# A change to a kernel

A Trainium2 kernel in raw Bass. Each change is traced through the code before it is run; then its result is given, and at the end why.

## The inputs

The reference program's inputs, by name, type and shape:

~~~text
x: int32 [64, 128]
L0_tok_lora_down: float32 [8000, 16]
L0_tok_lora_up: float32 [16, 1024]
L0_attn_A_log: float32 [1024, 16]
L0_attn_D: float32 [1024]
L0_attn_x_proj_w: float32 [64, 1024]
L0_attn_dt_proj_w: float32 [1024, 32]
L0_attn_dt_proj_b: float32 [1024]
L0_ffn_weight: float32 [1024, 1024]
L0_ffn_bias: float32 [1024]
~~~

## The kernel

This version passes the check below. Parts that the changes do not touch are left out, as marked.

~~~python
import concourse.bass as bass
from concourse import mybir
from contextlib import ExitStack
FP32 = mybir.dt.float32
BF16 = mybir.dt.bfloat16
I32 = mybir.dt.int32
U32 = mybir.dt.uint32
ALU = mybir.AluOpType
ACT = mybir.ActivationFunctionType
AX = mybir.AxisListType
P = 128
BATCH, SEQ = 64, 128
VOCAB, RANK = 8000, 16
DIM = 1024
STATE = 16
DTR = 32
XP = DTR + 2 * STATE
KT = DIM // P
GB = 4
GROUPS = BATCH // GB
GT = GB * SEQ
HT = KT // 2
HD = HT * P
STACK = 6 * RANK
UNITS = STATE * 2
# ... lines 26 to 28 left out
MIN_NORMAL = 2.0 ** -6
ROUND = 1.5 * 2.0 ** 20
WEIGHT_PARTS = (0, 1, 2, 0, 1, 0)
W_X = 0
W_Z = W_X + DIM
W_H = W_Z + DIM
W_D = W_H + DIM
W_G = W_D + DIM
W_BC = W_G + RANK
# ... lines 38 to 59 stand in the diff
PLAN_FIRST = slot_plan(0, False, True)
PLAN = [slot_plan(0, True, True), slot_plan(1, True, True)]
PLAN_LAST = slot_plan(1, True, False)
N0 = len(PROLOGUE)
NG = len(PLAN[0]) + len(PLAN[1])
assert N0 % 2 == 0 and NG % 2 == 0 and UNITS % NP == 0 and UNITS % NH == 0 and UNITS % NDA == 0
def static(g, value):
    return isinstance(g, int) and g == value
def slot_at(g, h, kind, arg):
    if static(g, 0) and h == 0:
# ... lines 70 to 73 left out
def slot_no(g, h, kind, arg):
    return g * NG + (N0 - 2 + slot_at(g, h, kind, arg))
def slot_side(g, h, kind, arg):
    return slot_at(g, h, kind, arg) % 2
TAIL = slot_no(GROUPS - 1, 1, "S", UNITS - 1) + 1
def setup_stage(nc, d, s):
    with ExitStack() as ctx:
        sb = lambda name, shape, dt: ctx.enter_context(nc.sbuf_tensor(name, shape, dt))
        pb = lambda name, shape, dt: ctx.enter_context(nc.psum_tensor(name, shape, dt))
        sem = lambda name: ctx.enter_context(nc.semaphore(name))
# ... lines 84 to 94 left out
        part = sb("part", [RANK, 3, W_COLS], BF16)
# ... lines 96 to 100 left out
        ids_in, u_in, a_in, w_in, d_in = (sem(n) for n in ("ids_in", "u_in", "a_in", "w_in", "d_in"))
        ident_ok, zero_ok, uc_ok, uct_done, uct_ok = (sem(n) for n in ("ident_ok", "zero_ok", "uc_ok", "uct_done", "uct_ok"))
        m_done, m_ok, z_done, part_ok, stacked = (sem(n) for n in ("m_done", "m_ok", "z_done", "part_ok", "stacked"))
        a_exp, dve_chain = sem("a_exp"), sem("dve_chain")
        block = ctx.enter_context(nc.Block())
        @block.sync
        def _(sp):
            sp.dma_start(w16[:, W_H:W_H + DIM], d["lora_up"]).then_inc(u_in, 16)
            sp.dma_start(xpw[:, :, :], d["xp_wT"].rearrange("(k p) n -> p k n", p=P)).then_inc(w_in, 16)
            sp.dma_start(dtw[:, :], d["dt_wT"]).then_inc(w_in, 16)
            sp.dma_start(drow[:, :], d["D"].to_broadcast([RANK, DIM])).then_inc(d_in, 16)
            sp.dma_start(s["dtb"][:, :], d["dt_b"]).then_inc(d_in, 16)
            for i in range(3):
                sp.wait_ge(part_ok, i + 1)
                for c, which in enumerate(WEIGHT_PARTS):
                    if which == i:
                        sp.dma_start(s["wst"][c * RANK:(c + 1) * RANK, :], part[:, i, :]).then_inc(stacked, 16)
            sp.wait_ge(stacked, 16 * len(WEIGHT_PARTS))
            sp.wait_ge(d_in, 32)
# ... lines 120 to 132 left out
        def _(pe):
            pe.wait_ge(ident_ok, 1)
            pe.wait_ge(uc_ok, 1)
            for k in range(KT):
                last = nc.tensor.transpose(p_ut[:, k * RANK:(k + 1) * RANK], w16[:, W_X + k * P:W_X + (k + 1) * P],
                                           s["ident"][0:RANK, 0:RANK])
            last.then_inc(uct_done, 1)
# ... lines 140 to 145 left out
            for k in range(KT):
                last = nc.tensor.matmul(p_m[0:DTR, 0:RANK], xpw[:, k, 0:DTR], uct[:, k, :], start=k == 0, stop=k == KT - 1)
            last.then_inc(m_done, 1)
            pe.wait_ge(m_ok, 1)
            for j in range(2):
                last = nc.tensor.matmul(p_z[0:RANK, j * 512:(j + 1) * 512], mdt[:, :], dtw[:, j * 512:(j + 1) * 512],
                                        start=True, stop=True)
            last.then_inc(z_done, 1)
        @block.vector
        def _(dve):
            chain = [0]
            def link(ins):
                chain[0] += 1
                ins.then_inc(dve_chain, 1)
                dve.wait_ge(dve_chain, chain[0])
# ... lines 161 to 163 left out
            nc.vector.tensor_scalar(w16[:, W_X:W_X + DIM], w16[:, W_H:W_H + DIM], usum[:, 1:2], None, ALU.add).then_inc(uc_ok, 1)
            dve.wait_ge(uct_done, 1)
            nc.vector.tensor_copy(uct[:, :, :], p_ut[:, 0:KT * RANK].rearrange("p (k n) -> p k n", k=KT)).then_inc(uct_ok, 1)
# ... lines 167 to 181 left out
            nc.vector.tensor_copy(part[:, 0, :], w16[:, :]).then_inc(part_ok, 1)
            dve.wait_ge(part_ok, 1)
            link(nc.vector.tensor_tensor(rest[:, :], w16[:, :], part[:, 0, :], ALU.subtract))
            nc.vector.tensor_copy(part[:, 1, :], rest[:, :]).then_inc(part_ok, 1)
            dve.wait_ge(part_ok, 2)
            nc.vector.tensor_tensor(part[:, 2, :], rest[:, :], part[:, 1, :], ALU.subtract).then_inc(part_ok, 1)
def scan_stage(nc, d, s):
    with ExitStack() as ctx:
        sb = lambda name, shape, dt: ctx.enter_context(nc.sbuf_tensor(name, shape, dt))
        pb = lambda name, shape, dt: ctx.enter_context(nc.psum_tensor(name, shape, dt))
        sem = lambda name: ctx.enter_context(nc.semaphore(name))
# ... lines 193 to 203 left out
        idcur = sb("idcur", [P, GB], U32)
# ... lines 205 to 207 left out
        wexp = sb("wexp", [P, DIM], FP32)
        wrow = sb("wrow", [1, P], FP32)
        ones = sb("ones1", [1, P], FP32)
        bnext = sb("bnext", [P, GB, STATE], FP32)
        bcur = sb("bcur", [P, GB, STATE], FP32)
# ... lines 213 to 219 stand in the diff
        v = sb("v", [P, 2, GB, HD], FP32)
        da = sb("da", [P, NDA, 2, GT], FP32)
        hs = sb("hs", [P, NH, 2 * GT], FP32)
        ps = sb("ps", [P, NP, 2, GT], FP32)
        h2t = sb("h2t", [P, HT, GT], FP32)
        h2o = sb("h2o", [P, 2, 2, HD], FP32)
        slot = pb("slot", [P, 2, 2 * GT], FP32)
        yp = pb("yp", [P, HT, GT], FP32)
        names = ("da_ready v_ready slot_full slot_read p_ready r_done y_read est_ready gathered z_ready e_ready "
                 "sp_ready dt_ready var_ready bcur_ready h2_stored c_stored h2o_ready zero_ok").split()
        (da_ready, v_ready, slot_full, slot_read, p_ready, r_done, y_read, est_ready, gathered, z_ready, e_ready,
         sp_ready, dt_ready, var_ready, bcur_ready, h2_stored0, c_stored, h2o_ready, zero_ok) = (sem(n) for n in names)
        pool_chain, dve_chain, eg_ok, mhalf_ok, w_in, wmax_col, wmax_row, wmax_one, wmax_bc, ones_ok, wq_ok = (
# ... lines 233 to 239 stand in the diff
        ident, wst = s["ident"], s["wst"]
        CHAIN = 14
        wraw = [ring[:, :, :, :].rearrange("p a b c -> p (a b c)").rearrange("p (k n) -> p k n", n=DIM)
                for ring in (v, ps)]
        def prep_slot(g, h, kind, arg):
            if isinstance(g, int) and g < 0:
                return PROLOGUE.index((kind, arg)), PROLOGUE.index((kind, arg)) % 2
            return slot_no(g, h, kind, arg), slot_side(g, h, kind, arg)
        def jobs(h, u, last):
            got = PREP_AT[h].get(u, [])
            return [] if last and h == 1 else got
        def z_no(g, h, q):
            return q if isinstance(g, int) and g < 0 else g * 4 + (2 + 2 * h + q)
# ... lines 253 to 268 left out
        def _(sp):
            def c_job(g, ahead):
                no, _ = prep_slot(g, 1, "C", 0)
                sp.wait_ge(slot_read, no + 1)
                sp.dma_start(d["c"][bass.ds(ahead, 1), :, :].rearrange("o n t -> (o n) t"),
                             ct[:, :]).then_inc(c_stored, 16)
                sp.wait_ge(c_stored, ahead * 16 + 16)
                for c in range(4):
                    if not (isinstance(g, int) and g < 0):
                        sp.wait_ge(p_ready, unit_no(g, 1, 8 * c + 7) + 1)
                    sp.dma_start(cbc[:, 4 * c:4 * c + 4, :],
                                 d["c"][bass.ds(ahead, 1), 4 * c:4 * c + 4, :].rearrange("o n t -> o (n t)")
                                 .to_broadcast([P, 4 * GT])).then_inc(c_loaded[c], 16)
# ... lines 282 to 288 stand in the diff
                if not (isinstance(g, int) and g == 0):
                    h2_job(g, 0, g - 1, 1)
                h2_job(g, 1, g, 0)
                if not last:
                    c_job(g, g + 1)
            wv = d["ffn_wT"].rearrange("(a k p) n -> a p k n", p=P, a=2)
            for i in range(2):
                sp.dma_start(wraw[i], wv[i]).then_inc(w_in, 16)
            c_job(-1, 0)
            groups(nc.sync, body)
            h2_job(GROUPS, 0, GROUPS - 1, 1)
            for bp in range(2):
                sp.wait_ge(h2_stored[bp], 16 * 2 * GROUPS)
        @block.gpsimd
        def _(pool):
            def ids_job(ahead):
                nc.gpsimd.tensor_copy(idcur[:, :], s["idx"][:, bass.ds(ahead * GB, GB)]).then_inc(pool_chain, 1)
            def gather_job():
                for b in range(GB):
                    nc.gpsimd.indirect_dma_start(
                        out=eraw[:, b, :], out_offset=None, in_=d["lora_down"],
                        in_offset=bass.IndirectOffsetOnAxis(ap=idcur[:, b:b + 1], axis=0)).then_inc(gathered, 16)
            def split(src, i, ahead, c):
# ... lines 312 to 315 left out
                nc.gpsimd.tensor_tensor(view[:, :, 0:3, :], times(src, 3), unit(3), ALU.mult).then_inc(pool_chain, 1)
                pool.wait_ge(pool_chain, at + 1)
                nc.gpsimd.tensor_tensor(erest[:, :, :], src, view[:, :, 0, :], ALU.subtract).then_inc(pool_chain, 1)
                pool.wait_ge(pool_chain, at + 2)
                nc.gpsimd.tensor_tensor(view[:, :, 3:5, :], times(erest[:, :, :], 2), unit(2), ALU.mult).then_inc(pool_chain, 1)
                pool.wait_ge(pool_chain, at + 3)
                nc.gpsimd.tensor_tensor(view[:, :, 5, :], erest[:, :, :], view[:, :, 3, :], ALU.subtract).then_inc(est_ready, 1)
                pool.wait_ge(est_ready, ahead * 2 + (i + 1))
            def split_job(ahead):
                pool.wait_ge(gathered, ahead * (16 * GB) + 16 * GB)
                split(eraw[:, :, :], 0, ahead, 1)
            def rstd_job(ahead):
# ... lines 328 to 331 left out
                nc.gpsimd.tensor_tensor(var[:, 2, :], var[:, 1, :], var[:, 1, :], ALU.mult).then_inc(pool_chain, 1)
                pool.wait_ge(pool_chain, at + 2)
                nc.gpsimd.tensor_tensor(var[:, 3, :], var[:, 2, :], var[:, 0, :], ALU.mult).then_inc(pool_chain, 1)
                pool.wait_ge(pool_chain, at + 3)
                nc.gpsimd.tensor_tensor(var[:, 2, :], var[:, 3, :], mhalf[:, :], ALU.mult).then_inc(pool_chain, 1)
                pool.wait_ge(pool_chain, at + 4)
                nc.gpsimd.tensor_tensor(var[:, 3, :], var[:, 2, :], c15[:, :], ALU.add).then_inc(pool_chain, 1)
                pool.wait_ge(pool_chain, at + 5)
                nc.gpsimd.tensor_tensor(var[:, 4, :], var[:, 3, :], var[:, 1, :], ALU.mult).then_inc(pool_chain, 1)
                pool.wait_ge(pool_chain, at + 6)
                nc.gpsimd.tensor_tensor(esc[:, :, :], eraw[:, :, :], var[:, 4, :].unsqueeze(2).to_broadcast([P, GB, RANK]),
# ... lines 343 to 352 stand in the diff
                if n % 4 == 0 and q == 0 and h == 0:
                    pool.wait_ge(c_loaded[n // 4], g * 16 + 16)
                pool.wait_ge(slot_read, sno + 1)
                b = back(g, h, u, NP)
                if b:
                    pool.wait_ge(r_done, unit_no(*b) + 1)
                nc.gpsimd.tensor_tensor(ps[:, u % NP, :, :], hs[:, u % NH, :].rearrange("p (j t) -> p j t", j=2),
                                        cbc[:, n:n + 1, :].to_broadcast([P, 2, GT]), ALU.mult).then_inc(p_ready, 1)
            def body(g, last):
                for h in range(2):
                    for u in range(UNITS):
                        if h == 1 and u == GATHER_AT and not last:
                            pool.wait_ge(pool_chain, g * CHAIN + (CHAIN + 1))
                        cmul(g, h, u)
                        if last and h == 1:
                            continue
                        if h == 1 and u == GATHER_AT - 1:
                            ids_job(g + 1)
                        if h == 1 and u == GATHER_AT:
                            gather_job()
                        if h == 1 and u == SPLIT_AT:
# ... lines 374 to 382 stand in the diff
            ids_job(0)
            pool.wait_ge(pool_chain, 1)
            gather_job()
# ... lines 386 to 393 stand in the diff
        def _(act):
            def softplus_job(g, h, q):
# ... lines 396 to 402 stand in the diff
                b = back(g, h, 2 * n, 4)
                if b:
                    act.wait_ge(slot_full, slot_no(b[0], b[1], "S", b[2] + 1) + 1)
                for i in range(GB):
                    m = nc.scalar.activation(v[:, n % 2, i, :], ut[:, h, i, :], ACT.Copy, scale=bcur[:, i, n:n + 1])
                m.then_inc(v_ready, 1)
            def exp_a(g, h, u):
                n, q = u // 2, u % 2
                b = back(g, h, u, NDA)
                if b:
                    act.wait_ge(slot_read, slot_no(b[0], b[1], "S", b[2]) + 1)
# ... lines 414 to 420 left out
            def body(g, last):
                for h in range(2):
                    if h == 0:
                        no = slot_no(g - 1, 1, "C", 0) if not isinstance(g, int) or g > 0 else PROLOGUE.index(("C", 0))
                        act.wait_ge(slot_read, no + 1)
                        if not static(g, 0):
                            act.wait_ge(v_ready, g * (2 * STATE))
                        nc.scalar.activation(bcur[:, :, :], bnext[:, :, :], ACT.Copy).then_inc(bcur_ready, 1)
                        act.wait_ge(bcur_ready, g + 1)
                    if h == 1:
                        no = slot_no(g, 0, "U", 1)
                    else:
                        no = slot_no(g - 1, 1, "U", 1) if not isinstance(g, int) or g > 0 else PROLOGUE.index(("U", 1))
                    act.wait_ge(slot_read, no + 1)
                    for u in range(UNITS):
                        if u % 2 == 0:
                            b_mul(g, h, u // 2)
                        exp_a(g, h, u)
                        if last and h == 1:
                            continue
                        for q in range(2):
# ... lines 442 to 448 stand in the diff
            act.wait_ge(wq_ok, KT)
            groups(nc.scalar, body)
        @block.tensor
        def _(pe):
            def free_slot(no):
                if isinstance(no, int) and no < 2:
                    return
                pe.wait_ge(slot_read, no - 1)
            def trans(g, h, u):
                n, q = u // 2, u % 2
                no, side = slot_no(g, h, "S", u), slot_side(g, h, "S", u)
                free_slot(no)
                if q == 0:
                    pe.wait_ge(v_ready, g * (2 * STATE) + (h * STATE + n + 1))
# ... lines 463 to 481 left out
            def h2_trans(no, side, bp, yno):
                free_slot(no)
                pe.wait_ge(y_read, yno)
                for b in range(2):
                    for t in range(HT):
                        m = nc.tensor.transpose(slot[:, side, b * HD + t * P:b * HD + (t + 1) * P],
                                                h2t[:, t, (2 * bp + b) * P:(2 * bp + b + 1) * P], ident[:, :])
                m.then_inc(slot_full, 1)
            def prep(g, h, kind, arg, ahead):
                no, side = prep_slot(g, h, kind, arg)
# ... lines 492 to 498 left out
                if kind == "G":
                    pe.wait_ge(slot_read, prep_slot(g, h, "E", 0)[0] + 1)
# ... lines 501 to 503 left out
                if kind == "C":
                    pe.wait_ge(slot_read, prep_slot(g, h, "R", 0)[0] + 1)
# ... lines 506 to 514 left out
                if kind == "U":
                    pe.wait_ge(slot_read, prep_slot(g, h, "X", arg)[0] + 1)
# ... lines 517 to 521 left out
            def body(g, last):
                for h in range(2):
                    first = isinstance(g, int) and g == 0 and h == 0
                    for u in range(UNITS):
                        trans(g, h, u)
                        if u in (LAG, LAG + 1):
                            residual(g, h, u - LAG)
# ... lines 529 to 537 stand in the diff
            pe.wait_ge(wmax_col, 1)
            nc.tensor.transpose(yp[0:1, 0, 0:P], wabs[:, 2:3], ident[:, :]).then_inc(wmax_row, 1)
            pe.wait_ge(wmax_one, 1)
            nc.tensor.matmul(yp[:, 1, 0:1], ones[0:1, :], wrow[0:1, 0:1], start=True, stop=True).then_inc(wmax_bc, 1)
            for kind, arg in PROLOGUE:
                prep(-1, 1, kind, arg, 0)
            groups(nc.tensor, body)
            for u in range(UNITS - LAG, UNITS):
                reduce_n(GROUPS - 1, 1, u)
            for bp in range(2):
                no, side = TAIL + bp, bp
                h2_trans(no, side, bp, 4 * GROUPS)
        @block.vector
        def _(dve):
            def scan(g, h, u):
                no, side = slot_no(g, h, "S", u), slot_side(g, h, "S", u)
                dve.wait_ge(da_ready, unit_no(g, h, u) + 1)
                dve.wait_ge(slot_full, no + 1)
# ... lines 556 to 558 left out
                nc.vector.tensor_tensor_scan(hs[:, u % NH, :], da[:, u % NDA, :, :].rearrange("p j t -> p (j t)"),
                                             slot[:, side, :], 0.0, ALU.mult, ALU.add).then_inc(slot_read, 1)
            def y_out(g, h, q):
                dve.wait_ge(r_done, unit_no(g, h, UNITS - 2 + q) + 1)
                nc.vector.tensor_copy(h2t[:, 2 * q:2 * q + 2, :], yp[:, 2 * q:2 * q + 2, :]).then_inc(y_read, 1)
            def h2_out(no, side, bp, g, h):
                dve.wait_ge(slot_full, no + 1)
                blk = g * 2 + h
                if not (isinstance(blk, int) and blk == 0):
# ... lines 568 to 579 stand in the diff
                if kind in "ER":
                    m = nc.vector.tensor_copy(et[:, int(kind == "R"), :], slot[:, side, :].bitcast(BF16)[0:STACK, 0:GT])
                if kind == "G":
                    nc.vector.tensor_tensor(eg[:, :, :], slot[:, side, 0:GB * RANK].rearrange("p (b n) -> p b n", b=GB),
                                            eraw[:, :, :], ALU.mult).then_inc(slot_read, 1)
                    dve.wait_ge(slot_read, no + 1)
                    nc.vector.reduce_sum(vsum[:, :], eg[:, :, :], axis=AX.X).then_inc(eg_ok, 1)
                    dve.wait_ge(eg_ok, ahead + 1)
                    nc.vector.tensor_scalar(var[:, 0, :], vsum[:, :], 0.0, EPS, ALU.max, ALU.add).then_inc(var_ready, 1)
# ... lines 589 to 595 left out
                if kind == "Z":
                    z = z_no(g, h, arg)
                    if not (isinstance(z, int) and z == 0):
                        dve.wait_ge(dt_ready, z)
                    for j in range(2):
                        k = (1 - h) * HT + 2 * arg + j
                        m = nc.vector.tensor_scalar(zb[:, j, :], slot[:, side, j * GT:(j + 1) * GT],
                                                    s["dtb"][:, k:k + 1], None, ALU.add)
                    m.then_inc(slot_read, 1)
                    dve.wait_ge(slot_read, no + 1)
# ... lines 606 to 612 stand in the diff
                    m = nc.vector.tensor_copy(ut[:, 1 - h, :, arg * 2 * P:(arg + 1) * 2 * P],
                                              slot[:, side, :].rearrange("p (b c) -> p b c", b=GB))
                m.then_inc(slot_read, 1)
            def body(g, last):
                for h in range(2):
                    first = isinstance(g, int) and g == 0 and h == 0
                    gp, hp = (g - 1, 1) if h == 0 else (g, 0)
                    for u in range(UNITS):
# ... lines 621 to 634 stand in the diff
            chain = [0]
            def link(ins):
                chain[0] += 1
                ins.then_inc(dve_chain, 1)
                dve.wait_ge(dve_chain, chain[0])
            dve.wait_ge(w_in, 32)
            for i in range(2):
                link(nc.vector.tensor_reduce(wabs[:, i:i + 1], wraw[i], AX.XY, ALU.max, apply_absolute_value=True))
            nc.vector.tensor_tensor(wabs[:, 2:3], wabs[:, 0:1], wabs[:, 1:2], ALU.max).then_inc(wmax_col, 1)
            dve.wait_ge(wmax_row, 1)
            nc.vector.reduce_max(wrow[0:1, 0:1], yp[0:1, 0, 0:P], axis=AX.X).then_inc(wmax_one, 1)
# ... lines 646 to 648 left out
            def round_weight(k):
# ... lines 650 to 653 left out
                link(nc.vector.tensor_tensor(wk, wk, wexp[:, :], ALU.add))
                nc.vector.tensor_tensor(s["wq"][:, k, :], wk, wexp[:, :], ALU.subtract).then_inc(wq_ok, 1)
                dve.wait_ge(wq_ok, k + 1)
            for i, (kind, arg) in enumerate(PROLOGUE):
                prep(-1, 1, kind, arg, 0)
                if i < KT:
                    round_weight(i)
            groups(nc.vector, body)
            for q in range(2):
# ... lines 663 to 674 stand in the diff
        mean = sb("mean", [P, BATCH], FP32)
        std = sb("std", [P, BATCH], FP32)
        rstd = sb("rstd", [P, BATCH], FP32)
        ext = sb("ext", [P, 2, BATCH], FP32)
        sc = sb("sc", [P, BATCH], FP32)
        nb = sb("nb", [P, BATCH], FP32)
        cm = sb("cm", [P, 4], FP32)
        row = sb("row2", [1, P], FP32)
# ... lines 683 to 698 stand in the diff
        names = ("identb_ok bias_in var_ok std_ok cm_ok row_done max_ok bc_done ones_ok scale_ok dve_chain h2_used "
                 "v_ready hb_ready q_ready qp_ready qt_ready acc_ready o_ready").split()
# ... lines 701 to 707 stand in the diff
        def turns(engine, body):
            body(0)
            with engine.Fori(1, TURNS) as i:
# ... lines 711 to 765 stand in the diff
            nc.tensor.transpose(p_m[0:1, 0:P], cm[:, 0:1], s["ident"][:, :]).then_inc(row_done, 1)
            pe.wait_ge(ones_ok, 1)
            pe.wait_ge(max_ok, 1)
            nc.tensor.matmul(p_m[:, P:P + 1], ones[0:1, :], row[0:1, 0:1], start=True, stop=True).then_inc(bc_done, 1)
            pe.wait_ge(identb_ok, 1)
            def transposes(i, j):
                pe.wait_ge(q_ready, i * UN + (j + 1))
                if not (static(i, 0) and j < 2):
                    pe.wait_ge(qt_ready, i * UN + (j - 1))
                for k in range(KT):
                    t = nc.tensor.transpose(qp[:, j % 2, k * P:(k + 1) * P], q[:, j % 2, k * P:(k + 1) * P], identb[:, :])
                t.then_inc(qp_ready, 1)
            def products(i, j):
                pe.wait_ge(qt_ready, i * UN + (j + 1))
                if not (static(i, 0) and j < 2):
# ... lines 781 to 794 stand in the diff
        def _(dve):
            chain = [0]
            def link(ins):
                chain[0] += 1
                ins.then_inc(dve_chain, 1)
                dve.wait_ge(dve_chain, chain[0])
            part = s["stats"][:, :, :, :].rearrange("p b h (a c) -> p b (h a) c", c=3)
            link(nc.vector.reduce_sum(ms[:, 0, :], part[:, :, :, 1], axis=AX.X))
            link(nc.vector.tensor_scalar(mean[:, :], ms[:, 0, :], 0.25, None, ALU.mult))
# ... lines 804 to 808 left out
            nc.vector.tensor_scalar(ms[:, 1, :], ms[:, 0, :], 1.0 / DIM, EPS, ALU.mult, ALU.add).then_inc(var_ok, 1)
            dve.wait_ge(std_ok, 1)
            link(nc.vector.reciprocal(rstd[:, :], std[:, :]))
            link(nc.vector.tensor_tensor(ext[:, 0, :], s["hmax"][:, :, 0], s["hmax"][:, :, 1], ALU.max))
            link(nc.vector.tensor_tensor(ext[:, 1, :], s["hmin"][:, :, 0], s["hmin"][:, :, 1], ALU.min))
# ... lines 814 to 816 left out
            link(nc.vector.tensor_tensor(ext[:, 0, :], ext[:, 0, :], rstd[:, :], ALU.mult))
            nc.vector.reduce_max(cm[:, 0:1], ext[:, 0, :], axis=AX.X).then_inc(cm_ok, 1)
# ... lines 819 to 821 left out
            nc.vector.reduce_max(row[0:1, 0:1], p_m[0:1, 0:P], axis=AX.X).then_inc(max_ok, 1)
            dve.wait_ge(bc_done, 1)
            link(nc.vector.tensor_scalar(cm[:, 1:2], p_m[:, P:P + 1], 1e-12, 1.0 / FP8_MAX, ALU.max, ALU.mult))
            link(nc.vector.reciprocal(cm[:, 2:3], cm[:, 1:2]))
# ... lines 826 to 863 stand in the diff
    d["h2"] = nc.dram_tensor("h2_scratch", (BATCH * SEQ, DIM), FP32, kind="Internal").ap()
    d["c"] = nc.dram_tensor("c_scratch", (GROUPS, STATE, GT), FP32, kind="Internal").ap()
    with ExitStack() as ctx:
        s = {}
        for name, shape, dt in (
                ("ident", [P, P], FP32),
                ("winv", [P, 1], FP32),
                ("stats", [P, BATCH, 2, 6], FP32),
                ("hmax", [P, BATCH, 2], FP32),
# ... lines 873 to 909 left out
~~~

## The check

Each version is built for the chip and then run in the instruction-level simulator with its race detector on. The run must end, and the outputs must be finite and agree with the reference within bounds. A version can fail by a data race, a semaphore race, a deadlock, NaN or inf, wrong values, a read of memory that it has not written, or a refusal by the build. The simulator fills memory that was never written with NaN and refuses most reads of bytes that still belong to an earlier tile. The race detector takes semaphore waits and drains, with what follows from them, as order. Queue order serves between TensorE's matmuls and transposes, except in the row-tile case below; on another engine it does not order a compute instruction's write after an earlier compute instruction's read, whatever the distance. It also counts as data races, when nothing orders them, two engines on one PSUM bank and 32-partition quadrant, reads included; two matmuls from different row tiles of one tiling mode into one bank and quadrant; and two Pool instructions in which different Q7 cores both read or both write the same 16 partitions, the cores being counted from each operand's start partition. A wait on an engine's compute instruction covers its earlier compute instructions. Most reads of SBUF or PSUM bytes last written under another tensor's name are refused, padding included.

## Change 1, to the kernel above

~~~diff
--- before.py
+++ after.py
@@ -38,22 +38,22 @@
 W_COLS = W_BC + 2 * STATE
 LAG = 3
 NDA, NH, NP = 2, 2, 4
-F_AT = 6
+F_AT = {6: 0, 9: 1}
 PREP_AT = {
-    0: {8: [("Z", 0)], 13: [("X", 0)], 14: [("U", 0), ("Z", 1)], 19: [("X", 1)], 20: [("U", 1)]},
-    1: {8: [("E", 0)], 9: [("G", 0)], 13: [("R", 0)], 14: [("C", 0)], 15: [("Z", 0)], 20: [("X", 0)],
-        21: [("U", 0), ("Z", 1)], 26: [("X", 1)], 27: [("U", 1)]},
+    0: {11: [("Z", 0)], 16: [("X", 0)], 17: [("U", 0)], 18: [("Z", 1)], 23: [("X", 1)], 24: [("U", 1)]},
+    1: {7: [("E", 0)], 8: [("G", 0)], 12: [("R", 0)], 13: [("C", 0)], 14: [("Z", 0)], 18: [("X", 0)],
+        19: [("U", 0)], 20: [("Z", 1)], 24: [("X", 1)], 25: [("U", 1)]},
 }
 PROLOGUE = [("E", 0), ("G", 0), ("R", 0), ("C", 0), ("Z", 0), ("X", 0), ("U", 0), ("Z", 1), ("X", 1), ("U", 1)]
-GATHER_AT, SPLIT_AT, RSTD_AT = 2, 6, 10
+GATHER_AT, SPLIT_AT, RSTD_AT = 2, 5, 9
 Z_AT = {h: {q: u for u, jobs in PREP_AT[h].items() for kind, q in jobs if kind == "Z"} for h in (0, 1)}
-ACT_AFTER, DT_AFTER = 3, 4
+ACT_AFTER = 3
 def slot_plan(h, final, prep):
     plan = []
     for u in range(UNITS):
         plan.append(("S", u))
-        if final and u == F_AT:
-            plan += [("F", 0), ("F", 1)]
+        if final and u in F_AT:
+            plan.append(("F", F_AT[u]))
         if prep:
             plan += PREP_AT[h].get(u, [])
     return plan
@@ -213,7 +213,6 @@
         cbc = sb("cbc", [P, STATE, GT], FP32)
         zb = sb("zb", [P, 2, GT], FP32)
         ez = sb("ez", [P, 2, GT], FP32)
-        m30 = sb("m30", [P, 1], FP32)
         ux = sb("ux", [P, 2, GT], FP32)
         dtt = sb("dtt", [P, 2, HT, GT], FP32)
         ut = sb("u_tok", [P, 2, GB, HD], FP32)
@@ -233,7 +232,6 @@
             sem(n) for n in ("pool_chain", "dve_chain1", "eg_ok", "mhalf_ok", "w_in1", "wmax_col", "wmax_row",
                              "wmax_one", "wmax_bc", "ones_ok1", "wq_ok"))
         h2_stored = [h2_stored0, sem("h2_stored1")]
-        m30_ok = sem("m30_ok")
         c_loaded = [sem(f"c_loaded{c}") for c in range(4)]
         block = ctx.enter_context(nc.Block())
         h2v = d["h2"].rearrange("(b p) c -> p b c", p=P)
@@ -282,7 +280,7 @@
             def h2_job(g, h, gp, hp):
                 for bp in range(2):
                     fno = (gp * 2 + hp) * 2 + bp
-                    sp.wait_ge(h2o_ready, fno * 2 + 2)
+                    sp.wait_ge(h2o_ready, fno + 1)
                     sp.dma_start(h2v[:, bass.ds(gp * GB + 2 * bp, 2), hp * HD:(hp + 1) * HD],
                                  h2o[:, bp, :, :]).then_inc(h2_stored[bp], 16)
             def body(g, last):
@@ -343,10 +341,6 @@
                                         ALU.mult).then_inc(pool_chain, 1)
                 pool.wait_ge(pool_chain, at + 7)
                 split(esc[:, :, :], 1, ahead, 11)
-            def dt_job(g, h, q, hn):
-                z = z_no(g, h, q)
-                pool.wait_ge(sp_ready, z + 1)
-                nc.gpsimd.tensor_tensor(dtt[:, hn, 2 * q:2 * q + 2, :], zb[:, :, :], ez[:, :, :], ALU.add).then_inc(dt_ready, 1)
             def cmul(g, h, u):
                 n, q = u // 2, u % 2
                 sno = slot_no(g, h, "S", u)
@@ -374,9 +368,6 @@
                             split_job(g + 1)
                         if h == 1 and u == RSTD_AT:
                             rstd_job(g + 1)
-                        for q in range(2):
-                            if u == Z_AT[h][q] + DT_AFTER:
-                                dt_job(g, h, q, 1 - h)
             nc.gpsimd.memset(mhalf[:, :], -0.5)
             nc.gpsimd.memset(one[:, :], 1.0)
             nc.gpsimd.memset(c15[:, :], 1.5).then_inc(mhalf_ok, 1)
@@ -386,8 +377,6 @@
             pool.wait_ge(mhalf_ok, 1)
             split_job(0)
             rstd_job(0)
-            for q in range(2):
-                dt_job(-1, 1, q, 0)
             pool.wait_ge(wq_ok, KT)
             groups(nc.gpsimd, body)
         @block.scalar
@@ -396,7 +385,6 @@
                 z = z_no(g, h, q)
                 act.wait_ge(z_ready, z + 1)
                 nc.scalar.activation(ez[:, :, :], ez[:, :, :], ACT.Exp).then_inc(e_ready, 1)
-                nc.scalar.activation(zb[:, :, :], zb[:, :, :], ACT.Relu, bias=m30[:, :])
                 act.wait_ge(e_ready, z + 1)
                 nc.scalar.activation(ez[:, :, :], ez[:, :, :], ACT.Ln, bias=1.0).then_inc(sp_ready, 1)
             def b_mul(g, h, n):
@@ -442,7 +430,6 @@
                             if u == Z_AT[h][q] + ACT_AFTER:
                                 softplus_job(g, h, q)
             nc.scalar.preload_act_table_set("natural_log_exp_and_others")
-            act.wait_ge(m30_ok, 1)
             for q in range(2):
                 softplus_job(-1, 1, q)
             act.wait_ge(zero_ok, 1)
@@ -529,9 +516,9 @@
                         b = back(g, h, u, LAG)
                         if b:
                             reduce_n(*b)
-                        if u == F_AT and not first:
-                            for bp in range(2):
-                                h2_trans(slot_no(g, h, "F", bp), slot_side(g, h, "F", bp), bp, g * 4 + 2 * h)
+                        if u in F_AT and not first:
+                            bp = F_AT[u]
+                            h2_trans(slot_no(g, h, "F", bp), slot_side(g, h, "F", bp), bp, g * 4 + 2 * h)
                         for kind, arg in jobs(h, u, last):
                             prep(g, h, kind, arg, g + 1)
             pe.wait_ge(ones_ok, 1)
@@ -568,12 +555,15 @@
                     dve.wait_ge(h2_stored[bp], blk * 16)
                 tile = g * GB + 2 * bp
                 for b in range(2):
-                    part = slot[:, side, b * HD:(b + 1) * HD]
-                    nc.vector.bn_stats(s["stats"][:, bass.ds(tile + b, 1), h, :].rearrange("p o f -> p (o f)"), part)
-                    nc.vector.tensor_scalar(h2o[:, bp, b, :], part, 1.0, None, ALU.mult, ALU.max,
-                                            accum_out=s["hmax"][:, bass.ds(tile + b, 1), h]).then_inc(h2o_ready, 1)
-                nc.vector.tensor_reduce(s["hmin"][:, bass.ds(tile, 2), h],
-                                        slot[:, side, :].rearrange("p (b c) -> p b c", b=2), AX.X, ALU.min).then_inc(slot_read, 1)
+                    m = nc.vector.tensor_scalar(h2o[:, bp, b, :], slot[:, side, b * HD:(b + 1) * HD], 1.0, None, ALU.mult,
+                                                ALU.max, accum_out=s["hmax"][:, bass.ds(tile + b, 1), h])
+                m.then_inc(slot_read, 1)
+            def h2_stats(no, bp, g, h):
+                tile = g * GB + 2 * bp
+                dve.wait_ge(slot_read, no + 1)
+                for b in range(2):
+                    nc.vector.bn_stats(s["stats"][:, bass.ds(tile + b, 1), h, :].rearrange("p o f -> p (o f)"), h2o[:, bp, b, :])
+                nc.vector.tensor_reduce(s["hmin"][:, bass.ds(tile, 2), h], h2o[:, bp, :, :], AX.X, ALU.min).then_inc(h2o_ready, 1)
             def prep(g, h, kind, arg, ahead):
                 no, side = prep_slot(g, h, kind, arg)
                 dve.wait_ge(slot_full, no + 1)
@@ -606,7 +596,11 @@
                     nc.vector.tensor_scalar(ez[:, :, :], zb[:, :, :], 30.0, None, ALU.min).then_inc(z_ready, 1)
                     return
                 if kind == "X":
-                    dve.wait_ge(dt_ready, z_no(g, h, arg) + 1)
+                    z = z_no(g, h, arg)
+                    dve.wait_ge(sp_ready, z + 1)
+                    nc.vector.tensor_tensor(dtt[:, 1 - h, 2 * arg:2 * arg + 2, :], zb[:, :, :], ez[:, :, :],
+                                            ALU.max).then_inc(dt_ready, 1)
+                    dve.wait_ge(dt_ready, z + 1)
                     m = nc.vector.tensor_tensor(ux[:, :, :], slot[:, side, :].rearrange("p (j t) -> p j t", j=2),
                                                 dtt[:, 1 - h, 2 * arg:2 * arg + 2, :], ALU.mult)
                 if kind == "U":
@@ -621,14 +615,16 @@
                         scan(g, h, u)
                         if not first and u in (LAG - 2, LAG - 1):
                             y_out(gp, hp, u - (LAG - 2))
-                        if u == F_AT and not first:
-                            for bp in range(2):
-                                h2_out(slot_no(g, h, "F", bp), slot_side(g, h, "F", bp), bp, gp, hp)
+                        if u in F_AT and not first:
+                            bp = F_AT[u]
+                            h2_out(slot_no(g, h, "F", bp), slot_side(g, h, "F", bp), bp, gp, hp)
+                        if u - 1 in F_AT and not first:
+                            bp = F_AT[u - 1]
+                            h2_stats(slot_no(g, h, "F", bp), bp, gp, hp)
                         for kind, arg in jobs(h, u, last):
                             prep(g, h, kind, arg, g + 1)
             nc.vector.tensor_copy(identb[:, :], ident[:, :])
             nc.vector.memset(ones[:, :], 1.0).then_inc(ones_ok, 1)
-            nc.vector.memset(m30[:, :], -30.0).then_inc(m30_ok, 1)
             for c in range(NDA):
                 z0 = nc.vector.memset(da[:, c, :, :].rearrange("p j (b t) -> p (j b) t", t=SEQ)[:, :, 0:1], 0.0)
             z0.then_inc(zero_ok, 1)
@@ -663,12 +659,14 @@
                 y_out(GROUPS - 1, 1, q)
             for bp in range(2):
                 h2_out(TAIL + bp, bp, bp, GROUPS - 1, 1)
+                h2_stats(TAIL + bp, bp, GROUPS - 1, 1)
 def ffn_stage(nc, d, s):
     with ExitStack() as ctx:
         sb = lambda name, shape, dt: ctx.enter_context(nc.sbuf_tensor(name, shape, dt))
         pb = lambda name, shape, dt: ctx.enter_context(nc.psum_tensor(name, shape, dt))
         sem = lambda name: ctx.enter_context(nc.semaphore(name))
-        UN = 4
+        UN = 8
+        OP = 4
         TURNS = BATCH // UN
         ms = sb("ms", [P, 4, BATCH], FP32)
         dev = sb("dev", [P, BATCH, 4], FP32)
@@ -683,16 +681,18 @@
         ones = sb("ones2", [1, P], FP32)
         identb = sb("identb", [P, P], BF16)
         wq = s["wq"]
-        bias = sb("bias", [P, DIM], FP32)
+        brow = sb("brow", [1, 2, DIM], FP32)
+        bpart = sb("bpart", [1, 3, DIM], BF16)
+        bst = sb("bst", [3, DIM], BF16)
+        ones3 = sb("ones3", [3, P], BF16)
         h2 = sb("h2_in", [P, UN, DIM], FP32)
-        hb = sb("hb", [P, 2, DIM], FP32)
         v = sb("v2", [P, 2, DIM], FP32)
         e = sb("e2", [P, DIM], FP32)
-        m = sb("m2", [P, DIM], FP32)
-        w = sb("w2", [P, DIM], FP32)
+        m = sb("m2", [P, 2, DIM], FP32)
+        w = sb("w2", [P, 2, DIM], FP32)
         q = sb("q2", [P, 2, DIM], BF16)
         qt = sb("qt", [P, 2, KT, P], BF16)
-        o = sb("o", [P, 2, DIM], FP32)
+        o = sb("o", [P, OP, DIM], FP32)
         p_m = pb("p_m", [P, 512], FP32)
         qp = pb("qp", [P, 2, KT * P], BF16)
         acc = pb("acc", [P, 2, DIM], FP32)
@@ -701,7 +701,9 @@
         (identb_ok, bias_in, var_ok, std_ok, cm_ok, row_done, max_ok, bc_done, ones_ok, scale_ok, dve_chain, _,
          v_ready, hb_ready, q_ready, qp_ready, qt_ready, acc_ready, o_ready) = (sem("f_" + n) for n in names)
         h2_in = [sem(f"f_h2_in{j}") for j in range(UN)]
-        o_out = [sem(f"f_o_out{j}") for j in range(2)]
+        o_out = [sem(f"f_o_out{j}") for j in range(OP)]
+        e_done = sem("f_e_done")
+        m_ready, w_ready, bpart_ok, bst_in, ones3_ok = (sem("f_" + n) for n in ("m_ready", "w_ready", "bpart_ok", "bst_in", "ones3_ok"))
         block = ctx.enter_context(nc.Block())
         h2v = d["h2"].rearrange("(b p) c -> p b c", p=P)
         ov = d["out"].rearrange("(b p) c -> p b c", p=P)
@@ -711,55 +713,64 @@
                 body(i)
         @block.sync
         def _(sp):
-            sp.dma_start(bias[:, :], d["ffn_b"].to_broadcast([P, DIM])).then_inc(bias_in, 16)
+            sp.dma_start(brow[:, 0, :], d["ffn_b"]).then_inc(bias_in, 16)
+            sp.wait_ge(bpart_ok, 1)
+            for i in range(3):
+                sp.dma_start(bst[i:i + 1, :], bpart[:, i, :]).then_inc(bst_in, 16)
             def body(i):
                 for j in range(UN):
-                    if not static(i, 0):
-                        sp.wait_ge(v_ready, i * UN + (j - UN + 1))
-                        sp.wait_ge(hb_ready, i * UN + (j - UN + 1))
-                    sp.dma_start(h2[:, j, :], h2v[:, bass.ds(i * UN + j, 1), :].rearrange("p o c -> p (o c)")).then_inc(h2_in[j], 16)
+                    sp.wait_ge(o_ready, i * UN + (j + 1))
+                    sp.dma_start(ov[:, bass.ds(i * UN + j, 1), :].rearrange("p o c -> p (o c)"), o[:, j % OP, :]).then_inc(o_out[j % OP], 16)
             turns(nc.sync, body)
+            for j in range(OP):
+                sp.wait_ge(o_out[j], 16 * (BATCH // OP))
         @block.gpsimd
         def _(pool):
-            pool.wait_ge(bias_in, 16)
             def body(i):
                 for j in range(UN):
-                    pool.wait_ge(h2_in[j], i * 16 + 16)
+                    pool.wait_ge(m_ready, i * UN + (j + 1))
                     if not (static(i, 0) and j < 2):
-                        pool.wait_ge(o_ready, i * UN + (j - 1))
-                    nc.gpsimd.tensor_tensor(hb[:, j % 2, :], h2[:, j, :], bias[:, :], ALU.add).then_inc(hb_ready, 1)
+                        pool.wait_ge(q_ready, i * UN + (j - 1))
+                    nc.gpsimd.tensor_tensor(w[:, j % 2, :], v[:, j % 2, :], m[:, j % 2, :], ALU.add).then_inc(w_ready, 1)
             turns(nc.gpsimd, body)
         @block.scalar
         def _(act):
+            def load(i, j):
+                act.dma_start(h2[:, j, :], h2v[:, bass.ds(i * UN + j, 1), :].rearrange("p o c -> p (o c)")).then_inc(h2_in[j], 16)
+            for j in range(4):
+                load(0, j)
             act.wait_ge(var_ok, 1)
             nc.scalar.activation(std[:, :], ms[:, 1, :], ACT.Sqrt).then_inc(std_ok, 1)
             act.wait_ge(scale_ok, 1)
-            def store(i, j):
-                act.wait_ge(o_ready, i * UN + (j + 1))
-                act.dma_start(ov[:, bass.ds(i * UN + j, 1), :].rearrange("p o c -> p (o c)"), o[:, j % 2, :]).then_inc(o_out[j % 2], 16)
-            def body(i):
-                for j in range(UN):
-                    act.wait_ge(h2_in[j], i * 16 + 16)
-                    if not (static(i, 0) and j < 2):
-                        act.wait_ge(q_ready, i * UN + (j - 1))
-                    nc.scalar.activation(v[:, j % 2, :], h2[:, j, :], ACT.Identity, bias=nb[:, bass.ds(i * UN + j, 1)],
-                                         scale=sc[:, bass.ds(i * UN + j, 1)]).then_inc(v_ready, 1)
-                    if not (static(i, 0) and j == 0):
-                        qt_copy(i, j - 1)
-                    if not (static(i, 0) and j < 2):
-                        store(i, j - 2)
             def qt_copy(i, j):
                 act.wait_ge(qp_ready, i * UN + (j + 1))
                 if not (static(i, 0) and j < 2):
                     act.wait_ge(acc_ready, i * UN + (j - 1))
                 nc.scalar.activation(qt[:, j % 2, :, :], qp[:, j % 2, :].rearrange("p (k t) -> p k t", k=KT),
                                      ACT.Copy).then_inc(qt_ready, 1)
-            turns(nc.scalar, body)
+            def body(i, last=False):
+                for j in range(UN):
+                    act.wait_ge(h2_in[j], i * 16 + 16)
+                    if not (static(i, 0) and j < 2):
+                        act.wait_ge(w_ready, i * UN + (j - 1))
+                    nc.scalar.activation(v[:, j % 2, :], h2[:, j, :], ACT.Identity, bias=nb[:, bass.ds(i * UN + j, 1)],
+                                         scale=sc[:, bass.ds(i * UN + j, 1)]).then_inc(v_ready, 1)
+                    if not (static(i, 0) and j < 2):
+                        qt_copy(*((i, j - 2) if j >= 2 else (i - 1, j + UN - 2)))
+                    if not (static(i, 0) and j < 4):
+                        act.wait_ge(o_ready, i * UN + (j - 3))
+                    if j < 4:
+                        load(i, j + 4)
+                    elif not last:
+                        load(i + 1, j - 4)
+            def first_and_last(body):
+                body(0)
+                with nc.scalar.Fori(1, TURNS - 1) as i:
+                    body(i)
+                body(TURNS - 1, True)
+            first_and_last(body)
+            qt_copy(TURNS - 1, UN - 2)
             qt_copy(TURNS - 1, UN - 1)
-            store(TURNS - 1, UN - 2)
-            store(TURNS - 1, UN - 1)
-            for j in range(2):
-                act.wait_ge(o_out[j], 16 * BATCH // 2)
         @block.tensor
         def _(pe):
             pe.wait_ge(cm_ok, 1)
@@ -781,14 +792,19 @@
                     pe.wait_ge(o_ready, i * UN + (j - 1))
                 for n in range(2):
                     for k in range(KT):
-                        t = nc.tensor.matmul(acc[:, j % 2, n * HD:(n + 1) * HD], qt[:, j % 2, k, :],
-                                             wq[:, k, n * HD:(n + 1) * HD], start=k == 0, stop=k == KT - 1)
+                        nc.tensor.matmul(acc[:, j % 2, n * HD:(n + 1) * HD], qt[:, j % 2, k, :],
+                                         wq[:, k, n * HD:(n + 1) * HD], start=k == 0, stop=False)
+                    if static(i, 0) and j == 0 and n == 0:
+                        pe.wait_ge(bst_in, 48)
+                        pe.wait_ge(ones3_ok, 1)
+                    t = nc.tensor.matmul(acc[:, j % 2, n * HD:(n + 1) * HD], ones3[:, :], bst[:, n * HD:(n + 1) * HD],
+                                         start=False, stop=True)
                 t.then_inc(acc_ready, 1)
             def body(i):
                 for j in range(UN):
                     transposes(i, j)
                     if not (static(i, 0) and j == 0):
-                        products(i, j - 1)
+                        products(*((i, j - 1) if j else (i - 1, UN - 1)))
             turns(nc.tensor, body)
             products(TURNS - 1, UN - 1)
         @block.vector
@@ -826,38 +842,47 @@
             link(nc.vector.tensor_tensor(cm[:, 3:4], cm[:, 1:2], s["winv"][:, :], ALU.mult))
             link(nc.vector.tensor_scalar(sc[:, :], rstd[:, :], cm[:, 2:3], None, ALU.mult))
             nc.vector.scalar_tensor_tensor(nb[:, :], mean[:, :], -1.0, sc[:, :], ALU.mult, ALU.mult).then_inc(scale_ok, 1)
-            def round_tile(i, j):
-                c = i * (3 * UN) + (chain0 + 3 * j)
+            nc.vector.memset(ones3[:, :], 1.0).then_inc(ones3_ok, 1)
+            link(nc.vector.reciprocal(cm[:, 2:3], cm[:, 3:4]))
+            dve.wait_ge(bias_in, 16)
+            link(nc.vector.tensor_scalar(brow[:, 0, :], brow[:, 0, :], cm[0:1, 2:3], None, ALU.mult))
+            link(nc.vector.tensor_copy(bpart[:, 0, :], brow[:, 0, :]))
+            link(nc.vector.tensor_tensor(brow[:, 1, :], brow[:, 0, :], bpart[:, 0, :], ALU.subtract))
+            link(nc.vector.tensor_copy(bpart[:, 1, :], brow[:, 1, :]))
+            nc.vector.tensor_tensor(bpart[:, 2, :], brow[:, 1, :], bpart[:, 1, :], ALU.subtract).then_inc(bpart_ok, 1)
+            def exponent(i, j):
                 dve.wait_ge(v_ready, i * UN + (j + 1))
+                if not (static(i, 0) and j == 0):
+                    dve.wait_ge(m_ready, i * UN + j)
                 nc.vector.tensor_scalar(e[:, :].bitcast(I32), v[:, j % 2, :].bitcast(I32), EXP_BITS, None,
-                                        ALU.bitwise_and).then_inc(dve_chain, 1)
-                dve.wait_ge(dve_chain, c + 1)
-                nc.vector.tensor_scalar(m[:, :], e[:, :], MIN_NORMAL, ROUND, ALU.max, ALU.mult).then_inc(dve_chain, 1)
-                dve.wait_ge(dve_chain, c + 2)
-                nc.vector.tensor_tensor(w[:, :], v[:, j % 2, :], m[:, :], ALU.add).then_inc(dve_chain, 1)
-                dve.wait_ge(dve_chain, c + 3)
+                                        ALU.bitwise_and).then_inc(e_done, 1)
+            def constant(i, j):
+                dve.wait_ge(e_done, i * UN + (j + 1))
+                nc.vector.tensor_scalar(m[:, j % 2, :], e[:, :], MIN_NORMAL, ROUND, ALU.max, ALU.mult).then_inc(m_ready, 1)
+            def rounded(i, j):
+                dve.wait_ge(w_ready, i * UN + (j + 1))
                 if not (static(i, 0) and j < 2):
                     dve.wait_ge(qp_ready, i * UN + (j - 1))
-                nc.vector.tensor_tensor(q[:, j % 2, :], w[:, :], m[:, :], ALU.subtract).then_inc(q_ready, 1)
+                nc.vector.tensor_tensor(q[:, j % 2, :], w[:, j % 2, :], m[:, j % 2, :], ALU.subtract).then_inc(q_ready, 1)
             def output(i, j):
                 dve.wait_ge(acc_ready, i * UN + (j + 1))
-                dve.wait_ge(hb_ready, i * UN + (j + 1))
-                if static(i, 0) and j < 2:
-                    pass
-                elif j < 2:
-                    dve.wait_ge(o_out[j % 2], i * 32 + 16 * (j // 2))
-                else:
-                    dve.wait_ge(o_out[j % 2], i * 32 + 16)
-                nc.vector.scalar_tensor_tensor(o[:, j % 2, :], acc[:, j % 2, :], cm[:, 3:4], hb[:, j % 2, :],
+                if not (static(i, 0) and j < OP):
+                    dve.wait_ge(o_out[j % OP], i * (16 * UN // OP) + 16 * (j // OP))
+                nc.vector.scalar_tensor_tensor(o[:, j % OP, :], acc[:, j % 2, :], cm[:, 3:4], h2[:, j, :],
                                                ALU.mult, ALU.add).then_inc(o_ready, 1)
             def body(i):
                 for j in range(UN):
-                    round_tile(i, j)
-                    if not (static(i, 0) and j < 2):
-                        gi, gj = (i, j - 2) if j >= 2 else (i - 1, j + 2)
+                    exponent(i, j)
+                    if not (static(i, 0) and j < 1):
+                        gi, gj = (i, j - 1) if j >= 1 else (i - 1, UN - 1)
+                        rounded(gi, gj)
+                    constant(i, j)
+                    if not (static(i, 0) and j < 3):
+                        gi, gj = (i, j - 3) if j >= 3 else (i - 1, j + UN - 3)
                         output(gi, gj)
-            chain0 = chain[0]
             turns(nc.vector, body)
+            rounded(TURNS - 1, UN - 1)
+            output(TURNS - 1, UN - 3)
             output(TURNS - 1, UN - 2)
             output(TURNS - 1, UN - 1)
 def build(nc, d):
~~~

### Trace

**Step 1. Hunks in order.**
- Plan: `F_AT` is `{6: 0, 9: 1}`, `PREP_AT` moves, SPLIT/RSTD go to 5 and 9, `DT_AFTER` goes.
- `m30`, `m30_ok` and the Relu go. `dt_job` leaves Pool, and DVE's X prep writes `dtt` with `ALU.max`.
- `h2_job` waits `fno + 1`. PE `h2_trans` and DVE `h2_out` are split over two units, and `h2_stats` reads `h2o`.
- FFN: UN=8, OP=4. Bias becomes three bf16 rows and a K=3 matmul. `hb` goes, and `m`, `w` get two slots, `o` four.
- SP stores, ACT loads, Pool adds `w`. DVE is pipelined as exponent/rounded/constant/output.

**Step 2. Slot numbering.** Half 0 has 32+2+6=40 entries and half 1 has 32+2+10=44, so NG=84 as before, even; N0=10. Half 0: S6 index 6, F0 7, S7 8, S8 9, S9 10, F1 11. Half 1: S7 8, E 9, S8 10, G 11, S9 12, F1 13. PE issues trans, F, prep, and DVE issues scan, F, stats, prep, which matches `slot_plan`. The body of `slot_at` for the first half is left out; its plan still lacks exactly two F entries.

**Step 3. Does the new prep schedule deadlock?** Half 1: Pool gathers after cmul 2 and splits after cmul 5; PE E at 7 waits for that split, which needs no later unit. G at 8 gives `var_ready`; `rstd_job` follows cmul 9; R at 12 follows. Scan 12 can wait on cmul 10, behind rstd, which waits only on G at 8. Z: half 0 at 11 and 18, softplus at 14 and 21, X at 16 and 23; half 1 at 14 and 20, softplus 17 and 23, X 18 and 24. ACT's softplus always stands before the exp of unit X+1, and needs only Z. No cycle.

**Step 4. Softplus.** `ez` = ln(1+exp(min(z,30))), then max with `zb`. Below 30 softplus exceeds z; above, z wins. The values agree. Hazards: X waits `sp_ready` z+1, so ACT's Ln is finished. The next Z waits `dt_ready` z, so X has read `zb` and `ez`. The prologue order Z0, X0, U0, Z1, X1 raises `dt_ready` to 1 before Z1 needs 1. `dve.wait_ge(dt_ready, z + 1)` orders the `ux` read.

Can `dtt[:, 1 - h]` still be in use? ACT read that half during the previous half, and scan 16 waited for `da_ready` of this one, later on the same ACT queue. ACT's next reading sits behind `slot_read` of U1, after X. `m30` has no remaining reader in the printed lines.

**Step 5. F blocks.** `h2_trans` F1 at 9 waits `y_read` g*4+2h, complete since units 1 and 2. `h2t` is rewritten only in the next half, after DVE waited F1's `slot_full`. `h2_out` reads both PSUM banks of its side and increments `slot_read` on the second instruction; a wait on it covers the first. `h2_stats` waits `slot_read, no + 1` before reading `h2o`, so the same-engine read after write that the Trainium skill's "VectorE: DVE Perf Modes" warns of is fenced. `h2o_ready` is now one per block: fno 0 waits 1, fno 1 waits 2, last fno 31 waits 32; 32 increments exist. Overwriting `h2o` waits `h2_stored[bp]`, which implies the stats reads too. The tail calls both functions.

**Step 6. FFN space.** New large buffers: h2 32 KiB, o 16, brow 8, v 8, m 8, w 8, bpart 6, e 4, q 4, qt 4, bst 2; about 105 KiB with the small ones, plus `wq` 16 and other persistent data. Far from the limit. PSUM: 1+2+4=7 banks.

**Step 7. Bias rows.** `cm[:, 2:3]` is overwritten after `sc` was linked, and `nb` does not read it. The value is 1/cm3, so (bias/cm3)·cm3 restores bias; three bf16 parts keep fp32-like precision. Every chain step is linked; `bpart_ok` is on the last. SP copies three rows, and 48 is their full sum. PE waits 48 and `ones3_ok` before the first such matmul. Shapes: ones3 [3,128], bst [3,512], output [128,512], one bank, `start=False` after the k group has set the bits. Both operands start at partition 0, so no different row start enters the bank.

**Step 8. DVE, Pool and ACT rings.** For tile T:
- exponent(T) waits `m_ready` T, so constant(T-1) has read `e`.
- constant(T) writes `m[T%2]`. Has rounded(T-2) finished reading it? rounded(T-2) was issued before constant(T-1), which exponent(T) waited for, and that covers it. Pool's read of tile T-2 is closed by rounded(T-1)'s `w_ready` T.
- Pool T waits `m_ready` T+1, which carries `v_ready`; rewriting `w` waits `q_ready` T-1, so rounded(T-2) has finished.
- ACT v(T) waits `w_ready` T-1: Pool read v(T-2), and DVE's exponent precedes that through `e_done` and `m_ready`.
- rounded(T) waits `qp_ready` T-1 for `q`.

**Step 9. Loads and stores.** At T ACT loads T+4 into the slot that held T-4, after `o_ready` T-3, meaning output(T-4). T=4: load(1,0) waits 1. T=8: load(1,4) waits 5, so output(4). T=59: load(7,7) waits 56. The final body loads only its own j 4..7. output reads `h2[:, j, :]` behind `v_ready`, hence behind `h2_in`. `o`: tile 4 waits 16 on `o_out[0]`, tile 13 (i=1, j=5) waits 48, with stores 1, 5, 9. Final 256 equals 16 stores of 16.

**Step 10. FFN progress.** ACT iteration T waits for output(T-4), in DVE iteration T-1. That needs v(T-1), w(T-2), and products(T-4), whose qt_copy(T-4) was in ACT iteration T-2. qt_copy(T-2) needs transposes(T-2), which needs rounded(T-2), also in DVE iteration T-1, and products(T-4) before it. products(T-4) needs output(T-6), earlier still. Nothing points forward. The wrapped pairs are right: j=0 gives UN-1 for rounded and UN-3 for output, and ACT gives UN-2. Epilogue: rounded(63), outputs 61 to 63, qt_copy 62 and 63, products(63); counts end at 64.

**Step 11. Weighing.** No fault emerges. The riskiest access is DVE's rewrite of `m[:, j % 2, :]` after its own earlier read, closed by `dve.wait_ge(m_ready, i * UN + j)` in `exponent`. Next is the K=3 matmul added to the K=128 group. Left-out lines remain a small doubt. The forecast is a pass.

Verdict before the run: it passes the check (chance of passing: 85 in 100).

### Result

The version passed the check.

## Why change 1 passed

A near version failed with a data race:

~~~text
RaceCondition: Single-core race (core 0)
WRITE(e2) without proper synchronization with prior op READ(e2) which is DVE instruction #2004, but this WRITE is only synchronized with DVE instructions through #2003.
Prior Instruction I-8177 : DVE TensorScalarPtr wait:S[f_e_done]>=1 out=[dt.float32@m2_set:[[2048, 128], [1, 1024]]] in=[dt.float32@e2_set:[[1024, 128], [1, 1024]], 0.015625, 1572864] op0=AluOpType.max reverse0=False op1=AluOpType.mult reverse1=False apply_transpose=False is_tensor_scalar_addr=False is_scalar_tensor_tensor=False is_tensor_tensor_scan=False negate_second_output=False  update:S[f_m_ready]++1
[cut]
~~~

From that version to this one (the hunks that bear on the fault; 9 others are left out):

~~~diff
--- before.py
+++ after.py
@@ -852,4 +853,6 @@
             def exponent(i, j):
                 dve.wait_ge(v_ready, i * UN + (j + 1))
+                if not (static(i, 0) and j == 0):
+                    dve.wait_ge(m_ready, i * UN + j)
                 nc.vector.tensor_scalar(e[:, :].bitcast(I32), v[:, j % 2, :].bitcast(I32), EXP_BITS, None,
                                         ALU.bitwise_and).then_inc(e_done, 1)
~~~

The change leaves one buffer `e` for every tile, while `m` and `w` now have two. DVE issues `constant(T-1)`, which reads `e`, perhaps an `output`, and then `exponent(T)`, which overwrites `e`. The check's rule decides: on an engine other than TensorE, queue order does not order a compute instruction's write after an earlier compute instruction's read.

No other wait covers that read. `v_ready` T+1 rests on `w_ready` T-1, which reaches back only to `constant(T-2)`. In this version `dve.wait_ge(m_ready, i * UN + j)` needs T increments of `m_ready`, the T-th being from `constant(T-1)`. Tile 1 waits 1 and tile 63 waits 63. Only tile 0 skips it, and it has no earlier tile.

The near version lacks exactly this wait. Its message names the read: a TensorScalarPtr waiting `S[f_e_done]>=1`, reading `e2_set`, writing `m2_set` and raising `f_m_ready`, so `constant(0)`. The unordered WRITE(e2) is not printed; it is likely `exponent(1)`. The kernel before the change also had one `e`, but `dve.wait_ge(dve_chain, c + 2)`, after the instruction that makes `m`, finished that read before the next tile.

The same line, together with rounded's `w_ready` wait, orders the rewriting of `m[:, j % 2, :]`.

On a chip. No chip run of this version is shown, and a pass in the simulator leaves that open.

The trace in hindsight. The forecast was right. Step 8 decided it: its first bullet, "so constant(T-1) has read `e`", is the fact that the near version breaks, and Step 11 names the same wait. Step 5 is false where it says "last fno 31 waits 32; 32 increments exist". With GROUPS 16 the last block is (15*2+1)*2+1 = 63, waits 64, and 64 increments exist; its conclusion stands. The pass settles for the checker the doubt over the K=3 matmul in the K=128 group. The `slot_at` body, exp_a's reads of `dtt`, `rstd_job`'s first wait and the dtype of `wq` rested on left-out lines.

To carry over. When a serial DVE chain is split into pipelined steps and some buffers are doubled, look at each buffer left single, and find the wait that finishes its last reader on the same engine before the next tile's write.
